# A change to a kernel

A Trainium2 kernel in raw Bass. Each change is traced through the code before it is run; then its result is given, and at the end why.

## The inputs

From the reference program:

~~~python
kernel_name = 'mk_adaln_d2_jaxref_r4_fc2bb1'
~~~

The reference program's inputs, by name, type and shape:

~~~text
L0_attn_x: float32 [4, 1024, 256]
L0_attn_wq_w: float32 [256, 256]
L0_attn_wq_b: float32 [256]
L0_attn_wk_w: float32 [256, 256]
L0_attn_wk_b: float32 [256]
L0_attn_wv_w: float32 [256, 256]
L0_attn_wv_b: float32 [256]
L0_attn_wo_w: float32 [256, 256]
L0_attn_wo_b: float32 [256]
L0_attn_qn_w: float32 [16]
L0_attn_kn_w: float32 [16]
L0_ffn_gate_v: float32 [8, 256]
L0_ffn_gate_g: float32 [8]
L0_ffn_gate_b: float32 [8]
L0_ffn_w1_v: float32 [8, 1024, 256]
L0_ffn_w1_g: float32 [8, 1024]
L0_ffn_b1: float32 [8, 1024]
L0_ffn_w2_v: float32 [8, 256, 1024]
L0_ffn_w2_g: float32 [8, 256]
L0_ffn_b2: float32 [8, 256]
L0_c: float32 [4, 256]
L0_wmod: float32 [256, 1536]
L1_attn_Wqkv: float32 [256, 768]
L1_attn_bqkv: float32 [768]
L1_attn_Wproj: float32 [256, 256]
L1_attn_bproj: float32 [256]
L1_ffn_ln_g: float32 [256]
L1_ffn_ln_b: float32 [256]
L1_ffn_rW: float32 [256, 8]
L1_ffn_rb: float32 [8]
L1_ffn_W1: float32 [8, 256, 512]
L1_ffn_b1: float32 [8, 512]
L1_ffn_W2: float32 [8, 512, 256]
L1_ffn_b2: float32 [8, 256]
L1_c: float32 [4, 256]
L1_wmod: float32 [256, 1536]
~~~

## The kernel

This version passes the check below. Parts that the changes do not touch are left out, as marked.

~~~python
from contextlib import ExitStack
import numpy as np
import concourse.bass as bass
from concourse import mybir
ACT = mybir.ActivationFunctionType
ALU = mybir.AluOpType
AX = mybir.AxisListType
F32 = mybir.dt.float32
BF16 = mybir.dt.bfloat16
F16 = mybir.dt.float16
U32 = mybir.dt.uint32
I32 = mybir.dt.int32
P = 128
B, L, D = 4, 1024, 256
LAYERS = 2
N_TOK = B * L
TILES = N_TOK // P
TPB = L // P
DC = D // P
HEADS, HD = 16, 16
HG = 4
STEPS = B * HEADS // HG
WINDOW = 64
# ... lines 24 to 29 stand in the diff
KROWS = SLOTS * HD
# ... lines 31 to 34 left out
QK = 4
HALF = 512
HT = HALF // P
def constants():
    r = np.arange(P)
    out = {}
    out["c_ident"] = np.eye(P, dtype=np.float32)
    out["c_heads"] = (r[:, None] // HD == r[None, :] // HD).astype(np.float32)
# ... lines 43 to 58 stand in the diff
    q = k - behind
    b, q = b + q // per, q % per
    if isinstance(b, int) and not 0 <= b < B:
        return None
    return b, q
def used(count):
    return not isinstance(count, int) or count > 0
class Program:
    def __init__(self, nc, dram, out):
        self.nc, self.dram, self.out = nc, dram, out
        self.ctx = ExitStack()
    def sb(self, ctx, name, shape, dt=F32):
        return ctx.enter_context(self.nc.sbuf_tensor(name, shape, dt))
    def ps(self, ctx, name, shape, dt=F32):
        return ctx.enter_context(self.nc.psum_tensor(name, shape, dt))
    def sem(self, ctx, name):
        handle = ctx.enter_context(self.nc.semaphore(name))
        ctx.callback(lambda: self.nc.gpsimd.sem_clear(handle))
        return handle
# ... lines 78 to 88 left out
    def resident(self, ctx):
        self.x = self.sb(ctx, "x_res", [P, TILES, D])
# ... lines 91 to 107 stand in the diff
            cT = self.sb(ctx, "cT", [P, 2, DC, B])
# ... lines 109 to 117 stand in the diff
            prow = self.ps(ctx, "prow", [P, 2, 3, 512])
            x_in = self.sem(ctx, "x_in")
            mod_in = self.sem(ctx, "mod_in")
            const_in = self.sem(ctx, "const_in")
            cast = self.sem(ctx, "cast")
# ... lines 123 to 128 left out
            with nc.Block() as block:
                @block.sync
                def _(sp):
                    for l in range(2):
                        for c in range(DC):
                            with nc.allow_non_contiguous_dma(reason="a small transposed load"):
# ... lines 135 to 154 stand in the diff
                    nc.scalar.activation(sgm[:, :, :, :], cT[:, :, :, :], ACT.Sigmoid).then_inc(sig, 1)
# ... lines 156 to 182 left out
                def _(pe):
                    pe.wait_ge(silu, 1)
                    for l in range(2):
                        for j in range(3):
                            for c in range(DC):
                                mm = nc.tensor.matmul(prow[0:B, l, j, :], sT[:, l, c, :], wmod[:, l, c, j * 512:(j + 1) * 512], start=(c == 0), stop=(c == DC - 1))
                        mm.then_inc(row_mm, 1)
                    pe.wait_ge(const_in, 48)
                    for l in range(2):
                        pe.wait_ge(mod_ready, l + 1)
                        for m in range(12):
                            tr = nc.tensor.transpose(pcol[:, l, m * B:(m + 1) * B], mod[:, l, m * P:(m + 1) * P], self.ident[0:B, 0:B])
                        tr.then_inc(col_mm, 1)
    def project(self, layer):
        nc, d = self.nc, self.dram
        rope = layer == 1
        with ExitStack() as ctx:
# ... lines 200 to 231 left out
            xn_ready, tr_done, mod_ready, h_ready, qk_done, v_done, v_ready = (sem(n) for n in ("xn_ready", "tr_done", "mod_ready", "h_ready", "qk_done", "v_done", "v_ready"))
            raw_ready, u_ready, side_ready, aux_done, mean_ready, rn_ready = (sem(n) for n in ("raw_ready", "u_ready", "side_ready", "aux_done", "mean_ready", "rn_ready"))
            rms_ready, wide_ready, spread_done = sem("rms_ready"), sem("wide_ready"), sem("spread_done")
# ... lines 235 to 240 stand in the diff
            HIGH = 3 if rope else 5
# ... lines 242 to 250 left out
                    slot(B - 1, k)
# ... lines 252 to 259 stand in the diff
                            sp.dma_start(cs[:, :, :], d["c_rope"]).then_inc(w_in, 16)
                            sp.dma_start(aux[:, :], d["c_swap"]).then_inc(w_in, 16)
                        else:
# ... lines 263 to 266 left out
                            sp.dma_start(bv[:, :], d["L0_attn_wv_b"].partition_broadcast(P)).then_inc(w_in, 16)
# ... lines 268 to 276 stand in the diff
                                sp.wait_ge(v_ready, n + 1)
                                sp.dma_start(vd[:, bass.ds(n - QK + 1, HT), :], vt[:, q // QK, :, :, :].rearrange("p t h e -> p t (h e)")).then_inc(v_out[q // QK], 16)
# ... lines 279 to 288 left out
                def _(pool):
# ... lines 290 to 293 left out
                    def slot(b, k):
# ... lines 295 to 300 left out
                        if rope and (at := unit(b, k, 1)):
                            n, q = UNITS * at[0] + at[1], at[1]
                            half = q // QK
# ... lines 304 to 313 left out
                def _(dve):
                    dve.wait_ge(w_in, constants_in)
                    dve.wait_ge(vt_set, 2)
                    if not rope:
                        nc.vector.tensor_scalar(nw[:, :], nw[:, :], QK_SCALE, None, ALU.mult).then_inc(nw_scaled, 1)
                        dve.wait_ge(nw_scaled, 1)
                    def slot(b, k):
# ... lines 321 to 326 stand in the diff
                            ch = q % QK
                            dve.wait_ge(spread_done, n + 1)
                            if used(n - 3):
# ... lines 330 to 332 left out
                        if at := unit(b, k, 1):
                            n, q = UNITS * at[0] + at[1], at[1]
                            half, t = q // QK, q % QK
# ... lines 336 to 514 left out
    def attend(self, layer):
        nc = self.nc
        with ExitStack() as ctx:
            T = f"a{layer}_"
            SETS = 4
# ... lines 520 to 532 left out
            NBS, NBM = 3, 4
# ... lines 534 to 539 left out
# ... lines 540 to 546 stand in the diff
# ... lines 547 to 615 left out
            RS, RM = len(ring_s), len(ring_m)
# ... lines 617 to 658 left out
            def load(sp, par, b, hg):
                pd = self.parts_d[layer]
                for dst, base, slots in ((Qs[par], 0, SLOT_Q), (Ks[par], D, SLOT_K)):
                    for r in range(2):
                        row = bass.ds(hg * (HG * HD) + base + r * (2 * HD), 2 * HD)
                        for s, part in enumerate(slots):
                            src = pd[part, row, bass.ds(b * L, L)].rearrange("(g e) n -> e g n", e=HD)
                            sp.dma_start(dst[r * GROUP + s * HD:r * GROUP + (s + 1) * HD, :, :], src).then_inc(kq_in[par], 16)
                vsrc = self.v_d[layer][bass.ds(b * L, L), bass.ds(hg * (HG * 2 * HD), HG * 2 * HD)].rearrange("(t p) n -> p t n", p=P)
                sp.dma_start(V4[par][:, :, :, :].rearrange("p t h e -> p t (h e)"), vsrc).then_inc(kq_in[par], 16)
# ... lines 669 to 674 left out
            def pe_max(pe, at, par, s, pair, body=None):
                for n, u in enumerate((2 * pair, 2 * pair + 1)):
                    i, hs, k0, k1, part = maxu[u]
                    cols = k1 - k0
                    diag = k1 == (i + 1) * P
# ... lines 680 to 683 left out
                    for k, h in enumerate(hs):
                        mm = nc.tensor.matmul(pmx[:, at[n], k * cols:(k + 1) * cols], rows(Qs, par, h, KROWS)[:, i * P:(i + 1) * P],
                                              rows(Ks, par, h, KROWS)[:, k0:k1], start=(k == 0), stop=not diag, skip_group_check=True)
                    if not diag:
                        mm.then_inc(s_done, 1)
# ... lines 689 to 695 stand in the diff
# ... lines 696 to 700 left out
            def pe_st(pe, par, s, first):
                for u in (first, first + 1):
                    c, k, j, q0, q1, h0, per = expu[u]
                    free_s(pe, par, s, ("st", u))
                    g0, g1 = c * HALF + q0, c * HALF + q1
# ... lines 706 to 835 left out
# ... lines 836 to 843 stand in the diff
                    for s in range(STEPS):
# ... lines 845 to 852 stand in the diff
# ... lines 853 to 881 left out
                    def turn(b, last):
                        for hg in range(SETS):
                            pe.wait_ge(max_in[hg], 64 * b + 64)
                            pe_body(pe, hg, b, SETS - 1 - hg if last else 2)
# ... lines 886 to 903 left out
                    def turn(b, last):
                        for hg in range(SETS):
                            dve_step(dve, hg, b, SETS - 1 - hg if last else 2)
# ... lines 907 to 918 left out
                    def turn(b, last):
                        for hg in range(SETS):
                            act_step(act, hg, SETS * b + hg, SETS - 1 - hg if last else 2)
# ... lines 922 to 934 left out
            at = sb("at", [P, 2, 2, D])
            aT = sb("aT", [P, 2, 2, DC, P])
            y = sb("y", [P, 2, 2, D])
            gate = sb("gate", [P, B, D])
            ptr = self.ps(ctx, T + "ptr", [P, 2, 512])
            py = self.ps(ctx, T + "py", [P, 2, 512])
# ... lines 941 to 958 left out
                def _(sp):
                    sp.dma_start(wo[:, :, :], d[wname].rearrange("(c p) n -> p c n", p=P)).then_inc(w_in, 16)
                    sp.dma_start(bo[:, :], d[bname].partition_broadcast(P)).then_inc(w_in, 16)
                    sp.dma_start(gate[:, :, :].rearrange("p b d -> p (b d)"), self.mod_d[layer, 0, :, :].rearrange("b d -> (b d)").partition_broadcast(P)).then_inc(w_in, 16)
# ... lines 963 to 1016 left out
    def moe(self, layer):
        nc = self.nc
        with ExitStack() as ctx:
# ... lines 1020 to 1023 left out
            NH = self.NH
# ... lines 1025 to 1028 left out
            self.gb = self.sb(ctx, T + "gb", [P, EXPERTS])
# ... lines 1030 to 1039 stand in the diff
                self.w2 = self.sb(inner, T + "w2", [P, EXPERTS, NH, 2, D], F16)
                if layer == 0:
# ... lines 1042 to 1048 stand in the diff
        w1_src = d["L0_w1T"] if normed else d["L1_ffn_W1"]
        w2_src = d["L0_w2T"] if normed else d["L1_ffn_W2"]
        with ExitStack() as ctx:
# ... lines 1052 to 1062 left out
            EM = EXPERTS * NH
            lg = self.lg[:, :, :].rearrange("p t e -> p (t e)")
            g1 = lg[:, 0:EM].rearrange("p (e m) -> p e m", m=NH)
# ... lines 1066 to 1069 left out
            w1_in = [sem("w1_in0"), sem("w1_in1")]
# ... lines 1071 to 1087 stand in the diff
                        sp.dma_start(st1[par], w1_src[bass.ds(e, 1), :, :].rearrange("a (c p) n -> p (a c) n", p=P)).then_inc(w1_in[par], 16)
                    def load2(e):
                        sp.dma_start(st2, w2_src[bass.ds(e, 1), :, :].rearrange("a (c p) n -> p (a c) n", p=P)).then_inc(w2_in, 16)
# ... lines 1091 to 1186 left out
    def moe_input(self, layer):
        nc, d, T = self.nc, self.dram, self.T
        twice = layer == 1
        with ExitStack() as ctx:
# ... lines 1191 to 1193 left out
            NORMS = 2 if twice else 1
# ... lines 1195 to 1203 left out
            rstd = sb("rstd", [P, NORMS, 2, HT])
            shift = sb("shift", [P, NORMS, 2, HT])
            zs = sb("zs", [P, NORMS, 2, HT, D])
# ... lines 1207 to 1212 stand in the diff
            small_in, gsq_ready, gss_done, groot, gch, eps_set, rows_in, lnr_in, x_out = (
                sem(n) for n in ("small_in", "gsq", "gss", "groot", "gch", "eps_set", "rows_in", "lnr_in", "x_out"))
            stats_ready, stats_seen, mv_ready, sd_ready, rstd_ready, shift_ready, normed, scaled, z_ready = (
                [sem(f"{n}{i}") for i in range(NORMS)] for n in ("stats_ready", "stats_seen", "mv_ready", "sd_ready", "rstd_ready", "shift_ready", "normed", "scaled", "z_ready"))
            gh_ready, x_ready, tr_done, zT_ready, lg_done, lt_ready, lg_out, hi_done, lo_next, lo_done = (
# ... lines 1218 to 1231 left out
            def at(b, k, behind):
                u = unit(b, k, behind)
                return u and (PER * u[0] + u[1], u[1], u[0])
            with nc.Block() as block:
                @block.gpsimd
# ... lines 1237 to 1242 stand in the diff
                            pool.wait_ge(z_ready[0], n + 1)
                            if used(n - 1):
                                pool.wait_ge(x_ready, n - 1)
                            pool.sem_inc(lo_next, 1)
                            nc.gpsimd.tensor_tensor(gh[:, h, :, :], zs[:, 0, h, :, :],
                                                    rows[:, 2, bass.ds(ub, 1), :].broadcast_to([P, HT, D]), ALU.mult).then_inc(gh_ready, 1)
                        if u := at(b, k, FINAL):
# ... lines 1250 to 1257 stand in the diff
                    sp.dma_start(self.gw[:, :, :], d["L1_ffn_rW" if twice else "L0_gateT"].rearrange("(c p) e -> p c e", p=P)).then_inc(small_in, 16)
                    sp.dma_start(self.gb[:, :], d["L1_ffn_rb" if twice else "L0_ffn_gate_b"].partition_broadcast(P)).then_inc(small_in, 16)
                    sp.dma_start(self.b1[:, :, :], d[f"L{layer}_b1c"]).then_inc(small_in, 16)
                    if not twice:
                        sp.dma_start(gg[:, :], d["L0_ffn_gate_g"].partition_broadcast(P)).then_inc(small_in, 16)
                    for j, kind in enumerate(KINDS):
                        sp.dma_start(rows[:, j, :, :].rearrange("p b d -> p (b d)"), self.mod_d[layer, kind, :, :].rearrange("b d -> (b d)").partition_broadcast(P)).then_inc(rows_in, 16)
# ... lines 1265 to 1274 stand in the diff
                    act.wait_ge(eps_set, 1)
# ... lines 1276 to 1280 left out
                    def slot(b, k):
                        for i in range(NORMS):
                            if u := at(b, k, i):
# ... lines 1284 to 1294 left out
                                for t in range(HT):
                                    src = self.x[:, bass.ds(HT * n + t, 1), :].rearrange("p a d -> p (a d)") if i == 0 else zs[:, 0, h, t, :]
                                    nc.scalar.activation(zs[:, i, h, t, :], src, ACT.Identity, bias=shift[:, i, h, t:t + 1], scale=rstd[:, i, h, t:t + 1]).then_inc(normed[i], 1)
# ... lines 1298 to 1304 stand in the diff
# ... lines 1305 to 1402 left out
    def moe_route(self, layer):
        nc, d, T = self.nc, self.dram, self.T
        TE = TILES * EXPERTS
        with ExitStack() as ctx:
# ... lines 1407 to 1414 left out
            at = sb("at", [P, TILES])
# ... lines 1416 to 1427 left out
            const_in, ones_set, mask_ready, sums, ch, shifted, ex_ready = (sem(n) for n in ("const_in", "rones_set", "mask_ready", "sums", "rch", "shifted", "ex_ready"))
            with nc.Block() as block:
                @block.sync
                def _(sp):
                    sp.dma_start(iota[:, :], d["c_iota"]).then_inc(const_in, 16)
                    sp.dma_start(low[:, :], d["c_before"]).then_inc(const_in, 16)
                @block.gpsimd
                def _(pool):
                    pool.memset(ones[:, :], 1.0).then_inc(ones_set, 1)
                @block.scalar
                def _(act):
                    if layer == 1:
                        act.wait_ge(shifted, 1)
                        nc.scalar.activation(te["tmp"][:, :, :], te["tmp"][:, :, :], ACT.Exp).then_inc(ex_ready, 1)
                @block.tensor
                def _(pe):
                    pe.wait_ge(const_in, 32)
                    pe.wait_ge(ones_set, 1)
                    pe.wait_ge(mask_ready, 1)
                    mask = te["mask"][:, :, :].rearrange("p t e -> p e t")
                    nc.tensor.matmul(pw[:, 0:TE], low[:, :], mask, start=True, stop=True)
                    nc.tensor.matmul(pc[:, 0:TE], ones[:, 0:P], mask, start=True, stop=True).then_inc(sums, 1)
                @block.vector
                def _(dve):
                    n = [0]
                    def link(ins):
                        n[0] += 1
                        ins.then_inc(ch, 1)
                        dve.wait_ge(ch, n[0])
# ... lines 1457 to 1474 left out
                    if layer == 1:
# ... lines 1476 to 1480 left out
                        for k, oh in enumerate((oh1, oh2)):
                            link(tt(eq, tmp, oh, ALU.mult))
                            link(nc.vector.tensor_reduce(self.wt[:, k, :], eq, AX.X, ALU.add))
                        link(tt(at[:, :], self.wt[:, 0, :], self.wt[:, 1, :], ALU.add))
# ... lines 1485 to 1490 stand in the diff
                    prev, ne, incl, base = (e8[k][:, :] for k in ("prev", "n", "incl", "base"))
# ... lines 1492 to 1494 left out
                    link(nc.vector.tensor_copy(e8["prev"][:, 1:EXPERTS], et["sum"][:, 0:EXPERTS - 1, TILES - 1]))
# ... lines 1496 to 1513 left out
    def moe_tiles(self, layer):
        nc, d, T, H, NH = self.nc, self.dram, self.T, self.H, self.NH
        func = ACT.Silu if layer == 0 else ACT.Gelu
        PAIRS = ((0, 0), (0, 1), (1, 0))
        with ExitStack() as ctx:
# ... lines 1519 to 1521 left out
# ... lines 1522 to 1569 stand in the diff
                        pe.wait_ge(x_in[par], n_in)
                        for hl in range(2):
                            for c in range(DC):
                                for a in range(2):
                                    o = ((hl * DC + c) * 2 + a) * P
                                    tr = nc.tensor.transpose(pt[:, par, o:o + P], xr[:, par, a, hl * D + c * P:hl * D + (c + 1) * P], self.ident_h[:, :])
                        tr.then_inc(tr_done, 1)
# ... lines 1577 to 1635 left out
                def _(dve):
# ... lines 1637 to 1645 stand in the diff
                            if layer == 0:
                                nc.vector.tensor_tensor(ys[:, a, :], src, self.s2[:, bass.ds(e, 1), :].rearrange("p a n -> p (a n)"), ALU.mult).then_inc(ys_ready, 1)
# ... lines 1648 to 1655 stand in the diff
                            dve.wait_ge(act_done, NH * j + 2 * g + 2 + 8)
                            hi, lo = (hh[:, par, 2 * g:2 * g + 2, w, :] for w in range(2))
                            nc.vector.tensor_copy(hi, hf[:, g % 2, :, :]).then_inc(hi_done, 1)
                            dve.wait_ge(hi_done, G * j + g + 1)
                            nc.vector.tensor_tensor(lo, hf[:, g % 2, :, :], hi, ALU.subtract).then_inc(lo_done, 1)
# ... lines 1661 to 1730 stand in the diff
        a[f"L0_attn_w{n}_wT"] = np.ascontiguousarray(a.pop(f"L0_attn_w{n}_w").T)
# ... lines 1732 to 1740 left out
def kernel(**inputs):
# ... lines 1742 to 1745 left out
    dram = {n: nc.dram_tensor(n, a.shape, mybir.dt.from_np(a.dtype), kind="ExternalInput").ap() for n, a in arrays.items()}
# ... lines 1747 to 1749 left out
~~~

## The check

Each version is built for the chip and then run in the instruction-level simulator with its race detector on. The run must end, and the outputs must be finite and agree with the reference within bounds. A version can fail by a data race, a semaphore race, a deadlock, NaN or inf, wrong values, a read of memory that it has not written, or a refusal by the build. The simulator fills memory that was never written with NaN and refuses most reads of bytes that still belong to an earlier tile.

## Change 1, to the kernel above

~~~diff
--- before.py
+++ after.py
@@ -24,6 +24,8 @@
 EXPERTS = 8
 ROWS = 256
 XT = 2 * N_TOK // ROWS + EXPERTS - 1
+META = 8
+WIDE = 2 * D + META
 EPS = 1e-5
 NEG = -1e30
 SLOTS = 3
@@ -43,16 +45,23 @@
     out["c_swap"] = ((r[:, None] ^ 1) == r[None, :]).astype(np.float32)
     q, k = r[:, None], r[None, :]
     causal = np.where(k <= q, 0.0, NEG).astype(np.float32)
-    out["c_causal"] = np.stack([causal, causal.T], 1)
+    out["c_causal"] = causal
     prev = np.where(q - (k - P) < WINDOW, 0.0, NEG)
     diag = np.where((k <= q) & (q - k < WINDOW), 0.0, NEG)
-    out["c_window"] = np.stack([np.concatenate([prev, diag], 1), np.concatenate([diag.T, prev.T], 1)], 1).astype(np.float32)
+    out["c_window"] = np.concatenate([prev, diag], 1).astype(np.float32)
     out["c_iota"] = np.tile(np.arange(64, dtype=np.float32), (P, 1))
     out["c_before"] = (r[:, None] < r[None, :]).astype(np.float32)
     inv = (1.0 / np.float32(10000.0) ** (np.arange(0, HD, 2, dtype=np.float32) / np.float32(HD))).astype(np.float32)
     ang = (np.arange(L, dtype=np.float32)[None, :] * inv[(r % HD) // 2][:, None]).astype(np.float32)
     sign = np.where(r % 2 == 0, -1.0, 1.0).astype(np.float32)[:, None]
     out["c_rope"] = (QK_SCALE * np.stack([np.cos(ang), np.sin(ang) * sign], 1)).astype(np.float32)
+    meta = np.zeros((P, TILES, 4), np.float32)
+    meta[:, :, 0] = np.arange(TILES)[None, :] * P + r[:, None]
+    meta[:, :, 1] = np.arange(TILES)[None, :] // TPB
+    out["c_meta"] = meta.reshape(P, TILES * 4)
+    null = np.zeros((P, 2, 4), np.float32)
+    null[:, :, 0] = N_TOK + 2 * r[:, None] + np.arange(2)[None, :]
+    out["c_null"] = null
     out["c_aug"] = np.full((KAUG - KROWS, 2 * L), AUG, dtype=np.float16)
     return out
 def unit_at(b, k, behind, per):
@@ -91,17 +100,20 @@
         self.ident = self.sb(ctx, "ident", [P, P])
         self.ident_bf = self.sb(ctx, "ident_bf", [P, P], BF16)
         self.ident_h = self.sb(ctx, "ident_h", [P, P], F16)
-        self.causal = self.sb(ctx, "causal", [P, 2, P], BF16)
-        self.window = self.sb(ctx, "window", [P, 2, 2 * P], BF16)
+        self.causal = self.sb(ctx, "causal", [P, P], BF16)
+        self.window = self.sb(ctx, "window", [P, 2 * P], BF16)
         self.mod_col = self.sb(ctx, "mod_col", [P, 2, 12, B])
         nc = self.nc
         keep = lambda n: ctx.enter_context(nc.semaphore(n))
-        self.zero_out, self.sent, self.got_in = keep("zero_out"), [keep("sent0"), keep("sent1")], [keep(f"got_in{i}") for i in range(4)]
+        self.zero_out, self.null_in, self.acc_out = keep("zero_out"), keep("null_in"), keep("acc_out")
+        self.sent = [[keep(f"sent{k}_{g}") for g in range(4)] for k in range(2)]
+        self.gate_got = [keep(f"gate_got{i}") for i in range(2)]
         self.mod_d = nc.dram_tensor("mod_d", (2, 4, B, D), F32, kind="Internal").ap()
         self.parts_d = nc.dram_tensor("parts_d", (2, 2, QK * P, N_TOK), F16, kind="Internal").ap()
         self.v_d = nc.dram_tensor("v_d", (2, N_TOK, 2 * D), F32, kind="Internal").ap()
-        self.x_d = nc.dram_tensor("x_d", (N_TOK, D), F32, kind="Internal").ap()
-        self.xs_d = [nc.dram_tensor(f"xs_d{i}", (XT * ROWS, 2 * D), F16, kind="Internal").ap() for i in range(2)]
+        self.gate_d = [nc.dram_tensor(f"gate_d{i}", (B, D), F32, kind="Internal").ap() for i in range(2)]
+        self.x_d = nc.dram_tensor("x_d", (N_TOK + ROWS, D), F32, kind="Internal").ap()
+        self.xs_d = [nc.dram_tensor(f"xs_d{i}", (XT * ROWS, WIDE), F16, kind="Internal").ap() for i in range(2)]
     def setup(self):
         nc, d = self.nc, self.dram
         with ExitStack() as ctx:
@@ -109,9 +121,11 @@
             sT = self.sb(ctx, "sT", [P, 2, DC, B])
             sgm = self.sb(ctx, "sgm", [P, 2, DC, B])
             wmod = self.sb(ctx, "wmod", [P, 2, DC, 6 * D])
-            stage = self.sb(ctx, "stage", [P, 6 * P])
+            stage = self.sb(ctx, "stage", [P, 3 * P])
             mod = self.sb(ctx, "mod", [B, 2, 6 * D])
             sign = self.sb(ctx, "sign", [B, 2, 2, D])
+            spare = self.sb(ctx, "spare", [P, 2, D])
+            spare_set = self.sem(ctx, "spare_set")
             mod_row = self.sb(ctx, "mod_row", [B, 2, 4, D])
             mod_out = self.sem(ctx, "mod_out")
             pcol = self.ps(ctx, "pcol", [P, 2, 512])
@@ -135,20 +149,25 @@
                                 sp.dma_start(cT[:, l, c, :], d[f"L{l}_c"][:, c * P:(c + 1) * P].rearrange("b p -> p b")).then_inc(mod_in, 16)
                         sp.dma_start(wmod[:, l, :, :], d[f"L{l}_wmod"].rearrange("(c p) n -> p c n", p=P)).then_inc(mod_in, 16)
                     sp.dma_start(self.ident[:, :], d["c_ident"]).then_inc(const_in, 16)
-                    sp.dma_start(stage[:, 0:2 * P], d["c_causal"].rearrange("p a n -> p (a n)")).then_inc(const_in, 16)
-                    sp.dma_start(stage[:, 2 * P:6 * P], d["c_window"].rearrange("p a n -> p (a n)")).then_inc(const_in, 16)
+                    sp.dma_start(stage[:, 0:P], d["c_causal"]).then_inc(const_in, 16)
+                    sp.dma_start(stage[:, P:3 * P], d["c_window"]).then_inc(const_in, 16)
                     sp.dma_start(self.x[:, :, :], d["L0_attn_x"].rearrange("b (t p) d -> p (b t) d", p=P)).then_inc(x_in, 16)
+                    sp.wait_ge(spare_set, 1)
+                    sp.dma_start(self.x_d[N_TOK:N_TOK + ROWS, :].rearrange("(p a) d -> p a d", a=2), spare[:, :, :]).then_inc(mod_out, 16)
                     sp.wait_ge(row_ready, 6)
                     sp.dma_start(self.mod_d.rearrange("l k b d -> b l k d"), mod_row[:, :, :, :]).then_inc(mod_out, 16)
-                    sp.wait_ge(mod_out, 16)
+                    for l in range(2):
+                        sp.dma_start(self.gate_d[l], mod_row[:, l, 1, :]).then_inc(mod_out, 16)
+                    sp.wait_ge(mod_out, 64)
                     sp.wait_ge(x_in, 16)
                 @block.gpsimd
                 def _(pool):
+                    pool.memset(spare[:, :, :], 0.0).then_inc(spare_set, 1)
                     pool.wait_ge(const_in, 48)
                     pool.tensor_copy(self.ident_bf[:, :], self.ident[:, :]).then_inc(cast, 1)
                     pool.tensor_copy(self.ident_h[:, :], self.ident[:, :]).then_inc(cast, 1)
-                    pool.tensor_copy(self.causal[:, :, :].rearrange("p a n -> p (a n)"), stage[:, 0:2 * P]).then_inc(cast, 1)
-                    pool.tensor_copy(self.window[:, :, :].rearrange("p a n -> p (a n)"), stage[:, 2 * P:6 * P]).then_inc(cast, 1)
+                    pool.tensor_copy(self.causal[:, :], stage[:, 0:P]).then_inc(cast, 1)
+                    pool.tensor_copy(self.window[:, :], stage[:, P:3 * P]).then_inc(cast, 1)
                 @block.scalar
                 def _(act):
                     act.wait_ge(mod_in, 16 * 6)
@@ -235,6 +254,7 @@
             un_ready, hi_ready, lo_ready, nw_scaled = (sem(n) for n in ("un_ready", "hi_ready", "lo_ready", "nw_scaled"))
             part_out = [sem(f"part_out{i}") for i in range(4)]
             v_out = [sem("v_out0"), sem("v_out1")]
+            x_in = sem("x_in")
             constants_in = 16 * (9 if not rope else 5)
             UNITS = 2 * QK
             AHEAD = 6
@@ -252,8 +272,14 @@
             with nc.Block() as block:
                 @block.sync
                 def _(sp):
+                    def load_x(b):
+                        xb = slice(b * TPB, (b + 1) * TPB)
+                        if b:
+                            sp.wait_ge(x_in, 16 * b)
+                        sp.dma_start(self.x[:, xb, :], self.x_d[b * L:(b + 1) * L, :].rearrange("(t p) d -> p t d", p=P)).then_inc(x_in, 16)
                     with nc.allow_non_contiguous_dma(reason="bias and norm columns"):
                         if rope:
+                            load_x(0)
                             sp.dma_start(w[:, :, :], d["L1_attn_Wqkv"].rearrange("(c p) n -> p c n", p=P)).then_inc(w_in, 16)
                             sp.dma_start(bias[:, :], d["L1_attn_bqkv"][0:2 * D].rearrange("(c p) -> p c", p=P)).then_inc(w_in, 16)
                             sp.dma_start(bv[:, :], d["L1_attn_bqkv"][2 * D:3 * D].partition_broadcast(P)).then_inc(w_in, 16)
@@ -268,9 +294,13 @@
                             sp.dma_start(nw[:, 0:1], d["qn_rep"].rearrange("(p a) -> p a", a=1)).then_inc(w_in, 16)
                             sp.dma_start(nw[:, 1:2], d["kn_rep"].rearrange("(p a) -> p a", a=1)).then_inc(w_in, 16)
                             sp.dma_start(aux[:, :], d["c_heads"]).then_inc(w_in, 16)
+                    if rope:
+                        load_x(1)
                     pd = self.parts_d[layer].rearrange("s (c p) n -> p c s n", p=P)
                     vd = self.v_d[layer].rearrange("(t p) n -> p t n", p=P)
                     def slot(b, k):
+                        if rope and isinstance(b, int) and b == 0 and k in (0, QK):
+                            load_x(2 + k // QK)
                         if at := unit(b, k, 1):
                             n, q = UNITS * at[0] + at[1], at[1]
                             if q % QK == QK - 1:
@@ -321,6 +351,8 @@
                         norm = unit(b, k, -AHEAD)
                         if norm:
                             n, q = UNITS * norm[0] + norm[1], norm[1]
+                            if rope and q == 0:
+                                dve.wait_ge(x_in, 16 * norm[0] + 16)
                             nc.vector.bn_stats(stats[:, q % 2, :], self.x[:, bass.ds(n, 1), :].rearrange("p a d -> p (a d)")).then_inc(stats_ready, 1)
                         if not rope and (at := unit(b, k, 5)):
                             n, q = UNITS * at[0] + at[1], at[1]
@@ -540,7 +572,7 @@
             s_done, m_done, nm_ready, split, nms_ready, nmT_done, nmp_ready = (sem(n) for n in ("s_done", "m_done", "nm_ready", "split", "nms_ready", "nmT_done", "nmp_ready"))
             st_done, exp_done, cut, cut_done, pv_done, acc_out, oT_done, norm_ch, norm_done = (
                 sem(n) for n in ("st_done", "exp_done", "cut", "cut_done", "pv_done", "acc_out", "oT_done", "norm_ch", "norm_done"))
-            zero, zeroed = sb("zero", [P, 2 * D], F16), sem("zeroed")
+            zero, zeroed = sb("zero", [P, 2, WIDE], F16), sem("zeroed")
             step_over = sem("step_over")
             maxu = self.max_units(layer)
             NM = len(maxu)
@@ -689,7 +721,7 @@
                 if diag:
                     nh = len(hs)
                     wide = P if layer else cols
-                    m = mask[:, 0, :] if layer else mask[:, 0, 2 * P - cols:2 * P]
+                    m = mask[:, :] if layer else mask[:, 2 * P - cols:2 * P]
                     for n in range(2):
                         out = pmx[:, at[n], 0:nh * cols].rearrange("p (h n) -> p h n", n=cols)[:, :, cols - wide:cols]
                         nc.tensor.matmul(out, self.ident_bf[:, :], m.unsqueeze(1).broadcast_to([P, nh, wide]), start=False, stop=True, skip_group_check=True).then_inc(s_done, 1)
@@ -836,8 +868,10 @@
             with nc.Block() as block:
                 @block.gpsimd
                 def _(pool):
-                    pool.memset(zero[:, :], 0.0).then_inc(zeroed, 1)
+                    pool.memset(zero[:, :, :], 0.0).then_inc(zeroed, 1)
                     pool.wait_ge(zeroed, 1)
+                    pool.dma_start(zero[:, :, 2 * D:WIDE].bitcast(F32), self.dram["c_null"]).then_inc(self.null_in, 16)
+                    pool.wait_ge(self.null_in, 16 * (layer + 1))
                     A = 6
                     assert XT * ROWS % (A * P) == 0 and XT * ROWS // (A * P) < STEPS
                     pool_split(pool, 0, 0)
@@ -845,8 +879,9 @@
                         if s < XT * ROWS // (A * P):
                             if s:
                                 pool.wait_ge(pv_done, NV * (s - 1) + 1)
-                            dst = self.xs_d[layer][s * A * P:(s + 1) * A * P, :].rearrange("(a p) n -> p a n", p=P)
-                            pool.dma_start(dst, zero[:, :].unsqueeze(1).broadcast_to([P, A, 2 * D])).then_inc(self.zero_out, 16)
+                            dst = self.xs_d[layer][s * A * P:(s + 1) * A * P, :].rearrange("(t p a) n -> p t (a n)", p=P, a=2)
+                            fill = zero[:, :, :].rearrange("p a n -> p (a n)").unsqueeze(1).broadcast_to([P, A // 2, 2 * WIDE])
+                            pool.dma_start(dst, fill).then_inc(self.zero_out, 16)
                         pool_step(pool, s % SETS, s, STEPS - 1 - s)
                     pool.wait_ge(self.zero_out, 16 * (XT * ROWS // (A * P)) * (layer + 1))
                 @block.sync
@@ -1030,10 +1065,10 @@
             self.slot = self.sb(ctx, T + "slot", [P, 2, TILES], U32)
             self.wt = self.sb(ctx, T + "wt", [P, 2, TILES])
             self.owner = self.sb(ctx, T + "owner", [P, XT], I32)
-            self.ys_d = nc.dram_tensor(T + "ys_d", (XT * ROWS, D), F32, kind="Internal").ap()
             self.lg = self.sb(ctx, T + "lg", [P, TILES, EXPERTS])
             with ExitStack() as inner:
-                self.zh = self.sb(inner, T + "zh", [P, TILES, 2, D], F16)
+                self.zh = self.sb(inner, T + "zh", [P, TILES, WIDE], F16)
+                self.meta = self.zh[:, :, 2 * D:WIDE].bitcast(F32)
                 self.moe_input(layer)
                 self.moe_route(layer)
                 self.w1 = self.sb(inner, T + "w1", [P, EXPERTS, DC, 2, self.H], F16)
@@ -1042,7 +1077,6 @@
                     self.s2 = self.sb(inner, T + "s2", [P, EXPERTS, D])
                 self.moe_weights(layer)
                 self.moe_tiles(layer)
-            self.moe_combine(layer)
     def moe_weights(self, layer):
         nc, d, T, H, NH = self.nc, self.dram, self.T, self.H, self.NH
         normed = layer == 0
@@ -1071,17 +1105,25 @@
             sum_ready = sem("sum_ready")
             sq1, ss1, sq2, ss2, root, rt_ch, s2_ready, hi1, lo1, hi2, lo2, ch, sqrt1_done = (
                 sem(n) for n in ("sq1", "ss1", "sq2", "ss2", "root", "rt_ch", "s2_ready", "hi1", "lo1", "hi2", "lo2", "wch", "sqrt1_done"))
-            sent = self.sent
+            sent, wt_set = self.sent, sem("wt_set")
+            GT = TILES // 4
             with nc.Block() as block:
                 @block.gpsimd
                 def _(pool):
                     pool.memset(ones[:, :], 1.0).then_inc(ones_set, 1)
-                    for t in range(TILES):
-                        for k in range(2):
-                            pool.indirect_dma_start(self.xs_d[layer][:, :], bass.IndirectOffsetOnAxis(ap=self.slot[:, k, t:t + 1], axis=0),
-                                                    self.zh[:, t, :, :].rearrange("p a d -> p (a d)"), None).then_inc(sent[k], 16)
                     for k in range(2):
-                        pool.wait_ge(sent[k], 16 * TILES * (layer + 1))
+                        for g in range(4):
+                            tiles = range(g * GT, (g + 1) * GT)
+                            if layer == 1 and k == 1:
+                                pool.wait_ge(sent[0][g], 16 * GT * (layer + 1))
+                                nc.gpsimd.tensor_copy(self.meta[:, g * GT:(g + 1) * GT, 2], self.wt[:, 1, g * GT:(g + 1) * GT]).then_inc(wt_set, 1)
+                                pool.wait_ge(wt_set, g + 1)
+                            for t in tiles:
+                                pool.indirect_dma_start(self.xs_d[layer][:, :], bass.IndirectOffsetOnAxis(ap=self.slot[:, k, t:t + 1], axis=0),
+                                                        self.zh[:, t, :], None).then_inc(sent[k][g], 16)
+                    for k in range(2):
+                        for g in range(4):
+                            pool.wait_ge(sent[k][g], 16 * GT * (layer + 1))
                 @block.sync
                 def _(sp):
                     def load1(e, par):
@@ -1207,6 +1249,8 @@
             gh = sb("gh", [P, 2, HT, D]) if twice else None
             zT = sb("zT", [P, 2, DC, P])
             lt = sb("lt", [P, 2, HT, EXPERTS])
+            ids = sb("ids", [P, TILES * 4])
+            ids_in, ids_set = sem("ids_in"), sem("ids_set")
             ptr = self.ps(ctx, T + "ptr", [P, 2, 512])
             plg = self.ps(ctx, T + "plg", [P, 2, 512])
             pgs = self.ps(ctx, T + "pgs", [P, 512])
@@ -1237,6 +1281,8 @@
                 def _(pool):
                     pool.memset(eps[:, :], EPS).then_inc(eps_set, 1)
                     pool.memset(ones[:, :], 1.0).then_inc(eps_set, 1)
+                    pool.wait_ge(ids_in, 16)
+                    nc.gpsimd.tensor_copy(self.meta, ids[:, :].rearrange("p (t m) -> p t m", m=4)).then_inc(ids_set, 1)
                     def slot(b, k):
                         if twice and (u := at(b, k, 1)):
                             n, h, ub = u
@@ -1250,8 +1296,8 @@
                             n, h, _ = u
                             pool.wait_ge(hi_done, n + 1)
                             pool.sem_inc(lo_next, 1)
-                            nc.gpsimd.tensor_tensor(self.zh[:, bass.ds(HT * n, HT), 1, :], zs[:, NORMS - 1, h, :, :],
-                                                    self.zh[:, bass.ds(HT * n, HT), 0, :], ALU.subtract).then_inc(lo_done, 1)
+                            nc.gpsimd.tensor_tensor(self.zh[:, bass.ds(HT * n, HT), D:2 * D], zs[:, NORMS - 1, h, :, :],
+                                                    self.zh[:, bass.ds(HT * n, HT), 0:D], ALU.subtract).then_inc(lo_done, 1)
                     run(pool, slot)
                 @block.sync
                 def _(sp):
@@ -1265,10 +1311,11 @@
                     if twice:
                         sp.dma_start(lnr[:, 0, :], d["L1_ffn_ln_g"].partition_broadcast(P)).then_inc(lnr_in, 16)
                         sp.dma_start(lnr[:, 1, :], d["L1_ffn_ln_b"].partition_broadcast(P)).then_inc(lnr_in, 16)
+                    sp.dma_start(ids[:, :], d["c_meta"]).then_inc(ids_in, 16)
                     with sp.Fori(0, B) as b:
                         if twice:
                             sp.wait_ge(x_ready, 2 * b + 2)
-                        sp.dma_start(self.x_d.rearrange("(t p) d -> p t d", p=P)[:, bass.ds(TPB * b, TPB), :], self.x[:, bass.ds(TPB * b, TPB), :]).then_inc(x_out, 16)
+                        sp.dma_start(self.x_d[0:N_TOK, :].rearrange("(t p) d -> p t d", p=P)[:, bass.ds(TPB * b, TPB), :], self.x[:, bass.ds(TPB * b, TPB), :]).then_inc(x_out, 16)
                     sp.wait_ge(x_out, 16 * B)
                 @block.scalar
                 def _(act):
@@ -1298,7 +1345,7 @@
                         if u := at(b, k, FINAL):
                             n, h, _ = u
                             act.wait_ge(z_ready[NORMS - 1], n + 1)
-                            nc.scalar.activation(self.zh[:, bass.ds(HT * n, HT), 0, :], zs[:, NORMS - 1, h, :, :], ACT.Copy).then_inc(hi_done, 1)
+                            nc.scalar.activation(self.zh[:, bass.ds(HT * n, HT), 0:D], zs[:, NORMS - 1, h, :, :], ACT.Copy).then_inc(hi_done, 1)
                             for t in range(HT):
                                 act.wait_ge(tr_done, HT * n + t + 1)
                                 nc.scalar.activation(zT[:, t % 2, :, :], ptr[:, t % 2, 0:D].rearrange("p (c n) -> p c n", c=DC), ACT.Copy).then_inc(zT_ready, 1)
@@ -1485,6 +1532,7 @@
                         link(ts(at[:, :], at[:, :], 1e-8, None, ALU.max))
                         link(nc.vector.reciprocal(at[:, :], at[:, :]))
                         link(tt(self.wt[:, :, :], self.wt[:, :, :], at[:, :].unsqueeze(1).broadcast_to([P, 2, TILES]), ALU.mult))
+                        link(nc.vector.tensor_copy(self.meta[:, :, 2], self.wt[:, 0, :]))
                     dve.wait_ge(sums, 1)
                     cnt, tot, slot = (et[k][:, :, :] for k in ("cnt", "sum", "slot"))
                     flat = lambda a: a.rearrange("p e t -> p (e t)")
@@ -1522,48 +1570,74 @@
             y = self.x[:, EXPERTS:EXPERTS + 4, :].rearrange("p (b a) d -> p b a d", b=2)
             ys = self.x[:, EXPERTS + 4:EXPERTS + 6, :]
             hf = self.x[:, EXPERTS + 6:EXPERTS + 10, :].rearrange("p (g q) n -> p g q n", g=2)
-            zh, used_to = self.zh[:, :, :, :].rearrange("p t w d -> p (t w d)"), 0
+            gt = self.x[:, EXPERTS + 10:EXPERTS + 14, :].rearrange("p (b a) d -> p b a d", b=2)
+            rowid = sb("rowid", [P, XT, 2, 2], U32)
+            rowwt = sb("rowwt", [P, XT, 2])
+            zh, used_to = self.zh[:, :, :].rearrange("p t w -> p (t w)"), 0
             def half(n):
                 nonlocal used_to
                 used_to += n
                 return zh[:, used_to - n:used_to]
-            xr = half(2 * 2 * 2 * D).rearrange("p (b a n) -> p b a n", b=2, a=2)
+            xr = half(2 * 2 * WIDE).rearrange("p (b a n) -> p b a n", b=2, a=2)
             xT = half(2 * 2 * DC * ROWS).rearrange("p (b h c n) -> p b h c n", b=2, h=2, c=DC)
             hh = half(2 * NH * 2 * ROWS).rearrange("p (b m h n) -> p b m h n", b=2, m=NH, h=2)
-            ys_ready = sem("ys_ready")
+            ys_ready, yb_ready, id_ready = sem("ys_ready"), sem("yb_ready"), sem("id_ready")
             pt = self.ps(ctx, T + "pt", [P, 2, 1024], F16)
             ph = self.ps(ctx, T + "ph", [P, 4, 512])
             py = self.ps(ctx, T + "py", [P, 2, 512])
             b2_in, tr_done, xT_ready, h_done, act_done, hi_done, lo_done, y_done, y_taken = (
                 sem(n) for n in ("b2_in", "ttr_done", "xT_ready", "h_done", "act_done", "thi_done", "tlo_done", "y_done", "y_taken"))
             x_in = [sem(f"x_in{i}") for i in range(2)]
-            y_out = [sem(f"y_out{i}") for i in range(2)]
+            acc_out, gate_got = self.acc_out, self.gate_got
+            acc0 = layer * 32 * XT
+            gate0 = [layer * 32 * len(range(par, XT, 2)) for par in range(2)]
+            stored = sem("stored")
             G = NH // 2
             with nc.Block() as block:
                 @block.sync
                 def _(sp):
                     sp.dma_start(b2[:, :, :], d[f"L{layer}_ffn_b2"].rearrange("e n -> (e n)").partition_broadcast(P).rearrange("p (e n) -> p e n", e=EXPERTS)).then_inc(b2_in, 16)
-                    for par in range(2):
-                        sp.sem_inc(y_out[par], 16)
                     def load(j, par):
                         sp.dma_start(xr[:, par, :, :], self.xs_d[layer][bass.ds(j * ROWS, ROWS), :].rearrange("(a p) n -> p a n", p=P)).then_inc(x_in[par], 16)
-                    def turn(j, par, more):
-                        if more:
-                            sp.wait_ge(tr_done, j + 3)
-                            load(j + 4, par)
-                        sp.wait_ge(y_taken, 2 * j + 4)
-                        sp.dma_start(self.ys_d[bass.ds(j * ROWS, ROWS), :].rearrange("(a p) n -> p a n", p=P), y[:, par, :, :]).then_inc(y_out[par], 16)
                     for j in range(4):
                         if j >= 2:
-                            sp.wait_ge(tr_done, j - 1)
+                            sp.wait_ge(xT_ready, j - 1)
                         load(j, j % 2)
                     with sp.Fori(0, (XT - 4) // 2) as r:
                         for par in range(2):
-                            turn(2 * r + par, par, True)
-                    for j in range((XT - 4) // 2 * 2, XT):
-                        turn(j, j % 2, j + 4 < XT)
-                    for par in range(2):
-                        sp.wait_ge(y_out[par], 16 * len(range(par, XT, 2)) + 16)
+                            j = 2 * r + par
+                            sp.wait_ge(xT_ready, j + 3)
+                            load(j + 4, par)
+                    for j in range((XT - 4) // 2 * 2, XT - 4):
+                        sp.wait_ge(xT_ready, j + 3)
+                        load(j + 4, j % 2)
+                    sp.wait_ge(acc_out, acc0 + 32 * XT)
+                    if layer == LAYERS - 1:
+                        for b in range(B):
+                            sp.dma_start(self.out[b, :, :], self.x_d[b * L:(b + 1) * L, :]).then_inc(stored, 16)
+                        sp.wait_ge(stored, 16 * B)
+                @block.gpsimd
+                def _(pool):
+                    def gates(j):
+                        pool.wait_ge(id_ready, j + 1)
+                        if j >= 2:
+                            pool.wait_ge(y_taken, 2 * (j - 2) + 4)
+                        for a in range(2):
+                            pool.indirect_dma_start(gt[:, j % 2, a, :], None, self.gate_d[layer][:, :],
+                                                    bass.IndirectOffsetOnAxis(ap=rowid[:, j, 1, a:a + 1], axis=0)).then_inc(gate_got[j % 2], 16)
+                    def add_rows(j):
+                        if j or layer:
+                            pool.wait_ge(acc_out, acc0 + 32 * j)
+                        for a in range(2):
+                            pool.wait_ge(yb_ready, 2 * j + a + 1)
+                            pool.indirect_dma_start(self.x_d[:, :], bass.IndirectOffsetOnAxis(ap=rowid[:, j, 0, a:a + 1], axis=0),
+                                                    y[:, j % 2, a, :], None, compute_op=ALU.add).then_inc(acc_out, 16)
+                    gates(0)
+                    for j in range(XT):
+                        if j + 1 < XT:
+                            gates(j + 1)
+                        add_rows(j)
+                    pool.wait_ge(acc_out, acc0 + 32 * XT)
                 @block.tensor
                 def _(pe):
                     def turned(j, par, n_in):
@@ -1637,9 +1711,11 @@
                     dve.sem_inc(lo_done, 2)
                     dve.sem_inc(y_taken, 2)
                     dve.wait_ge(b2_in, 16)
-                    def out(j, par, n_out):
+                    def out(j, par, half):
                         e = nc.vector.value_load(self.owner[0:1, bass.ds(j, 1)], min_val=0, max_val=EXPERTS - 1)
-                        dve.wait_ge(y_out[par], n_out)
+                        if used(j - 1):
+                            dve.wait_ge(acc_out, acc0 + 32 * (j - 1))
+                        dve.wait_ge(gate_got[par], gate0[par] + 32 * half + 32)
                         for a in range(2):
                             dve.wait_ge(y_done, 2 * j + a + 1)
                             src = py[:, a, 0:D]
@@ -1648,8 +1724,20 @@
                                 dve.wait_ge(ys_ready, 2 * j + a + 1)
                                 src = ys[:, a, :]
                             nc.vector.tensor_tensor(y[:, par, a, :], src, b2[:, bass.ds(e, 1), :].rearrange("p a n -> p (a n)"), ALU.add).then_inc(y_taken, 1)
+                            dve.wait_ge(y_taken, 2 * j + a + 3)
+                            if layer == 0:
+                                nc.vector.tensor_tensor(y[:, par, a, :], y[:, par, a, :], gt[:, par, a, :], ALU.mult).then_inc(yb_ready, 1)
+                            else:
+                                nc.vector.scalar_tensor_tensor(out=y[:, par, a, :], in0=y[:, par, a, :], scalar=rowwt[:, bass.ds(j, 1), a],
+                                                               in1=gt[:, par, a, :], op0=ALU.mult, op1=ALU.mult).then_inc(yb_ready, 1)
                     def turned(j, par):
                         dve.wait_ge(tr_done, j + 1)
+                        meta = xr[:, par, :, 2 * D:WIDE].bitcast(F32)
+                        at = lambda a: a[:, bass.ds(j, 1), :].rearrange("p o a -> p (o a)")
+                        ids = rowid[:, bass.ds(j, 1), :, :].rearrange("p o k a -> p (o k) a")
+                        if layer:
+                            nc.vector.tensor_copy(at(rowwt), meta[:, :, 2])
+                        nc.vector.tensor_copy(ids, meta[:, :, 0:2].rearrange("p a k -> p k a")).then_inc(id_ready, 1)
                         nc.vector.tensor_copy(xT[:, par, :, :, :].rearrange("p h c n -> p (h c n)"), pt[:, par, :]).then_inc(xT_ready, 1)
                     def tile(j, par):
                         for g in range(G):
@@ -1661,70 +1749,21 @@
                     turned(0, 0)
                     turned(1, 1)
                     tile(0, 0)
-                    with dve.Fori(0, (XT - 2) // 2) as r:
+                    for par in range(2):
+                        tile(par + 1, 1 - par)
+                        turned(par + 2, par)
+                        out(par, par, 0)
+                    with dve.Fori(1, (XT - 2) // 2) as r:
                         for par in range(2):
                             tile(2 * r + par + 1, 1 - par)
                             turned(2 * r + par + 2, par)
-                            out(2 * r + par, par, 16 * r + 16)
+                            out(2 * r + par, par, r)
                     for j in range((XT - 2) // 2 * 2, XT):
                         if j + 1 < XT:
                             tile(j + 1, (j + 1) % 2)
                         if j + 2 < XT:
                             turned(j + 2, j % 2)
-                        out(j, j % 2, 16 * (j // 2) + 16)
-    def moe_combine(self, layer):
-        nc, T = self.nc, self.T
-        with ExitStack() as ctx:
-            sb = lambda n, s, t=F32: self.sb(ctx, T + n, s, t)
-            NG = len(self.got_in)
-            gate = sb("gate", [P, B, D])
-            got = sb("got", [P, NG, 2, D])
-            gate_in, stored = self.sem(ctx, T + "gate_in"), self.sem(ctx, T + "stored")
-            x_in = [self.sem(ctx, T + f"x_back{b}") for b in range(B)]
-            got_in = self.got_in
-            got0 = layer * 32 * (TILES // NG)
-            ch, done = self.sem(ctx, T + "cch"), self.sem(ctx, T + "cdone")
-            with nc.Block() as block:
-                @block.sync
-                def _(sp):
-                    sp.dma_start(gate[:, :, :].rearrange("p b d -> p (b d)"), self.mod_d[layer, 1, :, :].rearrange("b d -> (b d)").partition_broadcast(P)).then_inc(gate_in, 16)
-                    for b in range(B):
-                        xb = slice(b * TPB, (b + 1) * TPB)
-                        sp.dma_start(self.x[:, xb, :], self.x_d.rearrange("(t p) d -> p t d", p=P)[:, xb, :]).then_inc(x_in[b], 16)
-                    if layer == LAYERS - 1:
-                        for n in range(2 * B):
-                            sp.wait_ge(done, HT * (n + 1))
-                            xh = slice(n * HT, (n + 1) * HT)
-                            sp.dma_start(self.out.rearrange("b (t p) d -> p (b t) d", p=P)[:, xh, :], self.x[:, xh, :]).then_inc(stored, 16)
-                        sp.wait_ge(stored, 16 * 2 * B)
-                @block.gpsimd
-                def _(pool):
-                    for t in range(TILES):
-                        if t >= NG:
-                            pool.wait_ge(done, t - NG + 1)
-                        for k in range(2):
-                            pool.indirect_dma_start(got[:, t % NG, k, :], None, self.ys_d[:, :],
-                                                    bass.IndirectOffsetOnAxis(ap=self.slot[:, k, t:t + 1], axis=0)).then_inc(got_in[t % NG], 16)
-                @block.vector
-                def _(dve):
-                    n = [0]
-                    def link(ins):
-                        n[0] += 1
-                        ins.then_inc(ch, 1)
-                        dve.wait_ge(ch, n[0])
-                    dve.wait_ge(gate_in, 16)
-                    for t in range(TILES):
-                        if t % TPB == 0:
-                            dve.wait_ge(x_in[t // TPB], 16)
-                        dve.wait_ge(got_in[t % NG], got0 + 32 * (t // NG) + 32)
-                        g0, g1 = got[:, t % NG, 0, :], got[:, t % NG, 1, :]
-                        if layer == 0:
-                            link(nc.vector.tensor_tensor(g0, g0, g1, ALU.add))
-                        else:
-                            link(nc.vector.tensor_scalar(g0, g0, self.wt[:, 0, t:t + 1], None, ALU.mult))
-                            link(nc.vector.scalar_tensor_tensor(out=g0, in0=g1, scalar=self.wt[:, 1, t:t + 1], in1=g0, op0=ALU.mult, op1=ALU.add))
-                        link(nc.vector.tensor_tensor(g0, g0, gate[:, t // TPB, :], ALU.mult))
-                        nc.vector.tensor_tensor(self.x[:, t, :], self.x[:, t, :], g0, ALU.add).then_inc(done, 1)
+                        out(j, j % 2, j // 2)
 def host_layout(inputs):
     a = {n: np.ascontiguousarray(v) for n, v in inputs.items()}
     for n in "qkvo":
~~~

### Trace

1. Hunks in order.
 - Constants: META=8, WIDE=2·256+8=520. XT=39, TILES=32. Masks lose their second plane; `c_meta` [P,128] and `c_null` [P,2,4] are new.
 - Resident: causal and window shrink. New kept semaphores `null_in`, `acc_out`, `sent[2][4]`, `gate_got[2]`. New `gate_d`; `x_d` has 4352 rows, `xs_d` rows are 520 wide.
 - Setup: `stage`, `spare`, `spare_set`, and the `mod_out` count.
 - Project: `x_in` and `load_x` for layer 1.
 - Attend: `zero` [P,2,520], the null DMA, the fill pattern, the mask index.
 - Moe: `zh` [P,32,520] and the `meta` view; combine is removed.
 - Weights: scatters in eight groups, `wt_set`.
 - Input: `ids`. Route: a copy into meta column 2.
 - Tiles: `gt`, `rowid`, `rowwt`, the gather, the accumulate into `x_d`, a peeled DVE loop, the final store.

2. Setup. `const_in` still receives ident, causal and window, 48. The spare DMA, mod_d and two gate_d DMAs give 16·4=64, matching `sp.wait_ge(mod_out, 64)`. The memset of `spare` precedes its DMA through `spare_set`. `mod_row[:, l, 1, :]` is kind 1, which the removed combine read as `self.mod_d[layer, 1, :, :]`. It is read after `row_ready` 6. The counts close.

3. Masks. `m = mask[:, :]` holds what plane 0 held, and stays two-dimensional for `m.unsqueeze(1)`. Whether an omitted line uses plane 1 cannot be seen; no printed line does.

4. Null rows. Is `zero` ready before the fill? The memset is awaited by `zeroed`, the 16-byte runs by `null_in` 16·(layer+1), and the kept count is 16 then 32. The bitcast starts at byte 1024 with row stride 1040, both multiples of 4. The fill covers 13 steps of 768 rows, 9984 in all. Row t·256+2p+a gets id 4096+2p+a, so each 256-row tile holds distinct ids 4096..4351, all inside `x_d`. The last fills are awaited by `zero_out`. Coverage and bounds hold.

5. Project, layer 1. `load_x(1)` waits 16, load 2 waits 32, load 3 waits 48, so one load is in flight at a time. DVE waits 16·b+16 at q=0, ahead of `bn_stats` on that batch; a later engine reading x needs statistics from DVE. Can SP miss loads 2 and 3 because b is a register? `unit` answers None only for an integer b outside 0..3, and unit(0,0,1) would be −1, so batch 0 must be traced with an integer. The body of `run` is omitted; the printed helpers support this. SP waits in `load_x` only on earlier loads, so no cycle arises there.

6. Metadata. Pool copies `ids` into `self.meta` after `ids_in` 16, and SP issues that DMA before its `x_ready` waits. The hi and lo writes cover columns 0:512 and meta covers 512:520, disjoint bytes. Route copies wt[0] into column 2 inside `link`. Integers up to 4351 are exact in fp32. Every row of `zh` is therefore written in full before it is scattered.

7. Scatters. A group has 8 tiles, 128 per layer. In layer 1 the k=1 overwrite of meta column 2 could hit a k=0 source in flight. `pool.wait_ge(sent[0][g], 16 * GT * (layer + 1))` is 256, the full total, before the copy. `wt_set` g+1 then precedes the k=1 DMAs. All eight sums are awaited at the end. This closes.

8. Tile input. load(j+4) reuses the slot of tile j+2 and waits `xT_ready` j+3. DVE's meta reads precede the counted xT copy in its strict FIFO queue; the Trainium skill states that FIFO and says that the next Vector op normally starts after the pipe drains, while warning that an unheld op may start earlier. Can the reload overtake the small meta read? The counted xT copy streams 1024 elements after it and then increments on completion, so an overtaking would need the older four-element read to outlast it. PE's reads are covered because `turned` waits `tr_done`. Loads are 4..37 in the loop (r=0..16), and 38 at j=34 with wait 37; parity 0 agrees.

9. Scratch space. `zh` has 16640 halves; xr takes 2080, xT 2048, hh 1024·NH, and the previous layout fitted 4096+1024·NH in 16384, so 32 more fit in 256 more. `gt` is x tiles 18..21, after hf at 14..17. SBUF growth is a few hundred bytes net per phase, partly repaid by the 768 bytes of masks; the total cannot be formed.

10. `rowid`. The destination [P,2(k),2(a)] matches the source `p a k -> p k a`, fp32 to U32. Turned covers 0,1; 2,3; 4..37 for r=1..17; then 38 at j=36. Pool waits `id_ready` j+1 before gates(j). In layer 1 `rowwt` is written in the same call, and DVE passes waits on its own later increments before `out(j)` reads it.

11. `gt` reuse. gates(j) waits `y_taken` 2j, met by out(j−2)'s second add: 2+2(j−1)=2j. The multiply that reads `gt` follows that add. Can the gather overwrite it? gates(2) is issued after add_rows(0), which waited `yb_ready` 2, both multiplies of tile 0. In general gates(j) follows add_rows(j−2) with `yb_ready` 2(j−2)+2. The weak wait is backed by this one.

12. `gate_got`. Parity 0 has 20 tiles, parity 1 has 19, so `gate0` in layer 1 is 640 and 608. Tile 0 waits base+32, tile 2 base+64, tile 38 base+32·20. The next gather on that parity comes after the multiplies, so partial increments cannot fill a count.

13. `y` reuse. out(j) waits acc0+32(j−1), tiles 0..j−2. out(2) waits acc0+32; out(38) waits acc0+1184. Nothing of tile j−1 is in flight before 32(j−1) is reached, since add_rows(j−1) waits that first. After the add, `y_taken` is 2+2j+a+1, matching `2 * j + a + 3`. The multiply increments `yb_ready` to 2j+a+1, awaited by the scatter.

14. Accumulation. The Trainium skill warns that accumulates need unique indices within a DMA and that overlapping accumulates lose writes. A tile belongs to one expert, so a token occurs once in it; null ids are unique. The two halves hold different rows. A token's other copy is in another tile, and `acc_out` acc0+32j orders tiles. fp32 to fp32 from the Pool queue is a legal accumulate.

15. Cycles. gates(1) needs turned(1), done before any `out`. gates(j) needs turned(j), before out(j−2). add_rows(j−2) precedes gates(j), and out(j) needs both. The chain progresses. The peeled prologue calls tile 1, turned 2, out 0, tile 2, turned 3, out 1; the loop does out 2..35, the tail 36..38.

16. Values and end. Layer 0 adds (y+b2)·gate per copy; layer 1 also multiplies by that copy's weight. Null rows land past row 4095 on zeroed storage, with gate id 0 valid. SP waits acc0+1248 before storing `x_d` to `out`; layer 0's sum is complete before project reloads x.

17. Weighing. No fault was established. The riskiest new access is the gather into `gt`, closed by `pool.wait_ge(yb_ready, 2 * j + a + 1)` in the preceding add_rows. What remains is omitted uses of the mask planes and the unsummed SBUF total. The expected result is a pass.

Verdict before the run: it passes the check (chance of passing: 82 in 100).

### Result

The version produced NaN or inf.

~~~text
NonfiniteError: m1_zh has 3 nan elements, 0.004507211538461539%
~~~

## Trying a fix

The message names `m1_zh`, so layer 1. Its 3 elements are 0.0045072% of 66560 = 128·520: one `self.zh[:, t, :]`, the source of a scatter, read as F16. Columns 512:520 hold fp32 metadata. The ids up to 4351 have low halves no larger than 0xF800, finite as fp16. The weight copied by `link(nc.vector.tensor_copy(self.meta[:, :, 2], self.wt[:, 0, :]))`, which set this off, has an arbitrary low half; about one in 32 has an all-ones fp16 exponent, about four in 128. Layer 0 carries no weight. The bytes are right and their type in transit is wrong. The reload into `xr` repeats the slip. A repair must type `xs_d`, its fill, scatter and reload as F32. A finite fp16 upper half cannot make an fp32 NaN, so full weights travel and the check stays meaningful.

~~~diff
--- before.py
+++ after.py
@@ -114,5 +114,5 @@
         self.gate_d = [nc.dram_tensor(f"gate_d{i}", (B, D), F32, kind="Internal").ap() for i in range(2)]
         self.x_d = nc.dram_tensor("x_d", (N_TOK + ROWS, D), F32, kind="Internal").ap()
-        self.xs_d = [nc.dram_tensor(f"xs_d{i}", (XT * ROWS, WIDE), F16, kind="Internal").ap() for i in range(2)]
+        self.xs_d = [nc.dram_tensor(f"xs_d{i}", (XT * ROWS, WIDE // 2), F32, kind="Internal").ap() for i in range(2)]
     def setup(self):
         nc, d = self.nc, self.dram
@@ -881,5 +881,5 @@
                                 pool.wait_ge(pv_done, NV * (s - 1) + 1)
                             dst = self.xs_d[layer][s * A * P:(s + 1) * A * P, :].rearrange("(t p a) n -> p t (a n)", p=P, a=2)
-                            fill = zero[:, :, :].rearrange("p a n -> p (a n)").unsqueeze(1).broadcast_to([P, A // 2, 2 * WIDE])
+                            fill = zero[:, :, :].bitcast(F32).rearrange("p a n -> p (a n)").unsqueeze(1).broadcast_to([P, A // 2, WIDE])
                             pool.dma_start(dst, fill).then_inc(self.zero_out, 16)
                         pool_step(pool, s % SETS, s, STEPS - 1 - s)
@@ -1121,5 +1121,5 @@
                             for t in tiles:
                                 pool.indirect_dma_start(self.xs_d[layer][:, :], bass.IndirectOffsetOnAxis(ap=self.slot[:, k, t:t + 1], axis=0),
-                                                        self.zh[:, t, :], None).then_inc(sent[k][g], 16)
+                                                        self.zh[:, t, :].bitcast(F32), None).then_inc(sent[k][g], 16)
                     for k in range(2):
                         for g in range(4):
@@ -1599,5 +1599,5 @@
                     sp.dma_start(b2[:, :, :], d[f"L{layer}_ffn_b2"].rearrange("e n -> (e n)").partition_broadcast(P).rearrange("p (e n) -> p e n", e=EXPERTS)).then_inc(b2_in, 16)
                     def load(j, par):
-                        sp.dma_start(xr[:, par, :, :], self.xs_d[layer][bass.ds(j * ROWS, ROWS), :].rearrange("(a p) n -> p a n", p=P)).then_inc(x_in[par], 16)
+                        sp.dma_start(xr[:, par, :, :].bitcast(F32), self.xs_d[layer][bass.ds(j * ROWS, ROWS), :].rearrange("(a p) n -> p a n", p=P)).then_inc(x_in[par], 16)
                     for j in range(4):
                         if j >= 2:
~~~

All three transfers keep their 1040-byte rows, counts and addresses, with F32 on both sides, so no cast arises. Real weights are finite fp32 and fp16 pairs stay finite. The transposes still read only columns 0:512 as F16. The risks are a left-out use of `xs_d` with the old type, the wider use of `bitcast`, and a later layer 1 fault in the weighted multiply or the accumulate, which the stop hid. Layer 0 having run through makes the last less likely. Chance of passing: 86 in 100.

The patched version passed the check.

The pass confirms that the type of the view through which the operands were read was at fault and shows no further failure; no chip ran it. The same bytes move in the same order, so the patch quiets the check and changes none of the data moved. "A repair must type" the rows "as F32" is too strong: U32 has the same width. The fill hunk, where every half-word was finite, is required by the new `xs_d` type and was not tested alone.

## Why change 1 failed

The deciding rule is inferred from the message's element count and from the patch that passed: the simulator tests a DMA's float operand for non-finite elements in the dtype of the view through which it is read. Before the change, `zh` rows held only finite F16 values, so no fp32 bits were read that way. On a chip only the checker's objection would be absent: the Trainium skill's DMA page calls the default operation memcpy and speaks of a cast only where dtypes differ.

The trace in hindsight. Step 6 states nothing false but stopped short. It says "Integers up to 4351 are exact in fp32" and closes on full initialisation, although the same step notes that route copies wt[0] into column 2. It asked who wrote the bytes and whether their fp32 values were right, but not what they are in the dtype of the next reader.

Step 7 then followed `self.zh[:, t, :]` into the DMA for ordering only. Step 4 checked the F16 fill for order, alignment and coverage, also without asking how its fp32 ids read as F16; they happen to be finite. The printed code showed the mixed types: `self.zh` declared F16, `self.meta` made by `.bitcast(F32)`, and F16 scatter and reload operands. The check lists NaN as a failure.

Step 8 leaned on relative durations for the small meta reads. The patched version keeps those lines, so they were not this failure. Step 17 is the false one: it expected a pass. It ranked the gather into `gt` as the main risk and missed the mixed-type row.

To carry over. When a change packs fp32 fields into an F16 row, check the bit pattern of each half-word under the dtype of every DMA operand that carries the row. Small integers can be harmless where real-valued weights are not. A view of the same bytes as F32, whose upper halves are finite F16 values or true fp32 fields, keeps the float check meaningful; a same-size integer view should avoid it.
